# A change to a kernel

A Trainium2 kernel in Tile for eight cores. Each change is traced through the code before it is run; then its result is given, and at the end why.

## The inputs

From the reference program:

~~~python
kernel_name = 'mk_vit_tower_d2_tok_img512_r4_68f498'
~~~

The reference program's inputs, by name, type and shape, before any split over the cores:

~~~text
x: bfloat16 [64, 3, 64, 64]
L0_tok_W: bfloat16 [128, 768]
L0_tok_b: bfloat16 [128]
L0_attn_W_in: bfloat16 [512, 128]
L0_attn_b_in: bfloat16 [512]
L0_attn_W_out: bfloat16 [128, 256]
L0_attn_b_out: bfloat16 [128]
L0_ffn_Wg: bfloat16 [128, 8]
L0_ffn_W1: bfloat16 [8, 128, 128]
L0_ffn_b1: bfloat16 [8, 128]
L0_ffn_W2: bfloat16 [8, 128, 128]
L0_ffn_b2: bfloat16 [8, 128]
L0_ffn_gamma: bfloat16 [8, 128]
L0_ffn_beta: bfloat16 [8, 128]
L1_attn_Wq: bfloat16 [8, 128, 128]
L1_attn_bq: bfloat16 [8, 128]
L1_attn_Wk: bfloat16 [8, 128, 128]
L1_attn_bk: bfloat16 [8, 128]
L1_attn_Wv: bfloat16 [8, 128, 128]
L1_attn_bv: bfloat16 [8, 128]
L1_attn_Wo: bfloat16 [1024, 128]
L1_ffn_gate_w: bfloat16 [8, 128]
L1_ffn_biases: bfloat16 [8]
L1_ffn_w1: bfloat16 [8, 128, 256]
L1_ffn_w3: bfloat16 [8, 128, 256]
L1_ffn_w2: bfloat16 [8, 256, 128]
L1_ffn_sw1: bfloat16 [128, 256]
L1_ffn_sw3: bfloat16 [128, 256]
L1_ffn_sw2: bfloat16 [256, 128]
~~~

## The kernel

This version passes the check below.

~~~python
import math
import concourse.bass as bass
import concourse.tile as tile
from concourse import mybir
BF = mybir.dt.bfloat16
F32 = mybir.dt.float32
ALU = mybir.AluOpType
ACT = mybir.ActivationFunctionType
AX = mybir.AxisListType
PS = bass.MemoryType.PSUM
CORES = ("core_a", "core_b", "hbm")
def input_shard_spec():
    return {
        "x": (CORES, None, None, None),
        "L1_attn_Wq": (CORES, None, None),
        "L1_attn_bq": (CORES, None),
        "L1_attn_Wk": (CORES, None, None),
        "L1_attn_bk": (CORES, None),
        "L1_attn_Wv": (CORES, None, None),
        "L1_attn_bv": (CORES, None),
        "L1_attn_Wo": (CORES, None),
    }
def kernel(tc, ins, outs):
    nc = tc.nc
    ins = {k: v[tuple(slice(None) for _ in v.shape)] for k, v in ins.items()}
    outs = [v[tuple(slice(None) for _ in v.shape)] for v in outs]
    class InOrder:
        def __init__(self, eng):
            self.eng = eng
        def __getattr__(self, name):
            f = getattr(self.eng, name)
            def call(*a, **k):
                r = f(*a, **k)
                return tc.keep_in_program_order(r) if hasattr(r, "ins") else r
            return call
    PE, DVE, SC, GP = InOrder(nc.tensor), InOrder(nc.vector), InOrder(nc.scalar), InOrder(nc.gpsimd)
    from contextlib import ExitStack
    with ExitStack() as es:
        wp = es.enter_context(tc.tile_pool(name="wp", bufs=1))
        sp = es.enter_context(tc.tile_pool(name="sp", bufs=2))
        pres = es.enter_context(tc.tile_pool(name="pres", bufs=1, space=PS))
        ptp = es.enter_context(tc.tile_pool(name="ptp", bufs=2, space=PS))
        pa = es.enter_context(tc.tile_pool(name="pa", bufs=4, space=PS))
        def W(shape, dt, name):
            return wp.tile(shape, dt, name=name)
        MM = lambda out, lhsT, rhs, start=False, stop=False: PE.matmul(
            out, lhsT, rhs, start=start, stop=stop, skip_group_check=True)
        x96 = W([96, 1024], BF, "x96")
        xs = ins["x"].rearrange("b c (i p) w -> (b c i) (p w)", p=16)
        for hh, q in ((0, nc.sync), (1, nc.scalar)):
            q.dma_start(x96[:, hh * 512:(hh + 1) * 512], xs[:, hh * 512:(hh + 1) * 512])
        SC.preload_act_table_set("natural_log_exp_and_others")
        tokW = W([128, 768], BF, "tokW")
        nc.sync.dma_start(tokW[:], ins["L0_tok_W"])
        Win = W([128, 4, 128], BF, "Win")
        nc.sync.dma_start(Win[:], ins["L0_attn_W_in"].rearrange("(c p) d -> p c d", p=128))
        tokb = W([1, 128], BF, "tokb")
        nc.sync.dma_start(tokb[:], ins["L0_tok_b"].unsqueeze(0))
        bin_ = W([1, 512], BF, "bin_")
        nc.sync.dma_start(bin_[:], ins["L0_attn_b_in"].unsqueeze(0))
        Wout = W([128, 256], BF, "Wout")
        nc.sync.dma_start(Wout[:], ins["L0_attn_W_out"])
        bout = W([1, 128], BF, "bout")
        nc.sync.dma_start(bout[:], ins["L0_attn_b_out"].unsqueeze(0))
        qkv = {}
        for n in ("Wq", "Wk", "Wv"):
            t = W([128, 128], BF, n)
            nc.sync.dma_start(t[:], ins["L1_attn_" + n][0])
            qkv[n] = t
        Wo = W([128, 128], BF, "Wo")
        nc.sync.dma_start(Wo[:], ins["L1_attn_Wo"])
        Wg = W([128, 8], BF, "Wg")
        nc.sync.dma_start(Wg[:], ins["L0_ffn_Wg"])
        W1 = W([128, 8, 128], BF, "W1")
        nc.sync.dma_start(W1[:], ins["L0_ffn_W1"].rearrange("e d h -> d e h"))
        W2 = W([128, 8, 128], BF, "W2")
        nc.sync.dma_start(W2[:], ins["L0_ffn_W2"].rearrange("e h d -> h e d"))
        w1 = W([128, 9, 256], BF, "w1")
        nc.sync.dma_start(w1[:, 8, :], ins["L1_ffn_sw1"])
        nc.sync.dma_start(w1[:, 0:8, :], ins["L1_ffn_w1"].rearrange("e d h -> d e h"))
        w3 = W([128, 9, 256], BF, "w3")
        nc.sync.dma_start(w3[:, 8, :], ins["L1_ffn_sw3"])
        nc.sync.dma_start(w3[:, 0:8, :], ins["L1_ffn_w3"].rearrange("e d h -> d e h"))
        w2 = W([128, 9, 2, 128], BF, "w2")
        nc.sync.dma_start(w2[:, 8], ins["L1_ffn_sw2"].rearrange("(h c) d -> h c d", c=2))
        nc.sync.dma_start(w2[:, 0:8], ins["L1_ffn_w2"].rearrange("e (h c) d -> h e c d", c=2))
        def ident(t):
            GP.memset(t[:], 0.0)
            GP.affine_select(out=t[:], in_=t[:], compare_op=ALU.not_equal, fill=1.0, base=0,
                             pattern=[[-1, 128]], channel_multiplier=1)
        idb = W([128, 128], BF, "idb")
        ident(idb)
        idf = W([128, 128], F32, "idf")
        ident(idf)
        zt = W([128, 512], BF, "zt")
        DVE.memset(zt[:], 0.0)
        junk = pres.tile([128, 512], F32, name="junk")
        def warm(n, w=512):
            for _ in range(n):
                MM(junk[:, 0:w], zt[:, 0:128], zt[:, 0:w], start=True, stop=True)
        warm(4)
        warm(1, 320)
        ones = W([1, 256], BF, "ones")
        DVE.memset(ones[:], 1.0)
        nq = W([128, 1], F32, "nq")
        DVE.memset(nq[:], -0.25)
        bqv = W([1, 256], BF, "bqv")
        GP.dma_start(bqv[:, 0:128], ins["L1_attn_bq"])
        GP.dma_start(bqv[:, 128:256], ins["L1_attn_bv"])
        oh = W([8, 8, 128], BF, "oh")
        GP.memset(oh[:], 0.0)
        GP.affine_select(out=oh[:], in_=oh[:], compare_op=ALU.not_equal, fill=1.0, base=0,
                         pattern=[[-1, 8], [0, 128]], channel_multiplier=1)
        b1 = W([8, 128], BF, "b1")
        GP.dma_start(b1[:], ins["L0_ffn_b1"])
        b2 = W([1, 8, 128], BF, "b2")
        GP.dma_start(b2[:], ins["L0_ffn_b2"].unsqueeze(0))
        gam = W([8, 128], BF, "gam")
        GP.dma_start(gam[:], ins["L0_ffn_gamma"])
        bet = W([8, 128], BF, "bet")
        GP.dma_start(bet[:], ins["L0_ffn_beta"])
        gw = W([8, 128], BF, "gw")
        GP.dma_start(gw[:], ins["L1_ffn_gate_w"])
        gbias = W([1, 8], BF, "gbias")
        GP.dma_start(gbias[:], ins["L1_ffn_biases"].unsqueeze(0))
        def transp(srcs, pool=ptp, tag="tp"):
            pt = pool.tile([128, len(srcs), 128], BF, name="pt", tag=tag)
            for i, s in enumerate(srcs):
                PE.transpose(pt[:, i, 0:s.shape[0]], s, idb[0:s.shape[0], 0:s.shape[0]])
            return pt
        xr = W([96, 2, 4, 8, 16], BF, "xr")
        xT = W([128, 2, 3, 128], BF, "xT")
        WT = W([128, 6, 128], BF, "WT")
        xv = x96[:].rearrange("p (h y j z) -> p h j y z", h=2, y=8, j=4)
        res = pres.tile([128, 128], F32, name="res")
        px = []
        for hh in range(2):
            DVE.tensor_copy(xr[:, hh], xv[:, hh])
            px.append(pa.tile([128, 4, 96], BF, name="px", tag="a"))
            for j in range(4):
                PE.transpose(px[hh][:, j, :], xr[:, hh, j].rearrange("p y z -> p (y z)"), idb[0:96, 0:96])
        for hh in range(2):
            d = xT[:, hh].rearrange("p c (b i j) -> p c b i j", b=8, i=4)
            SC.copy(d, px[hh][:].rearrange("p j (b c i) -> p c b i j", b=8, c=3))
        pt = [transp([tokW[:, i * 128:(i + 1) * 128] for i in (3 * h, 3 * h + 1, 3 * h + 2)]) for h in range(2)]
        DVE.tensor_copy(WT[:, 0:3], pt[0][:])
        DVE.tensor_copy(WT[:, 3:6], pt[1][:])
        pwin = transp([Win[:, i, :] for i in range(4)], pa, "a")
        MM(res[:], ones[:, 0:128], tokb[:], start=True)
        for k in range(6):
            MM(res[:], xT[:, k % 2, k // 2, :], WT[:, k, :], stop=(k == 5))
        bin2 = W([1, 512], BF, "bin2")
        DVE.tensor_scalar(bin2[:, 0:256], bin_[:, 0:256], 2.0, None, ALU.mult)
        WinT = W([128, 4, 128], BF, "WinT")
        SC.mul(WinT[:, 0:2], pwin[:, 0:2], 2.0)
        SC.copy(WinT[:, 2:4], pwin[:, 2:4])
        pto = transp([Wout[:, i * 128:(i + 1) * 128] for i in range(2)], pa, "a")
        pqkv = transp([qkv["Wq"][:], qkv["Wk"][:], qkv["Wv"][:]])
        pb = pa.tile([128, 2, 2], BF, name="pb", tag="a")
        PE.transpose(pb[:, 0, 0:1], bqv[:, 0:128], idb[0:1, 0:1])
        PE.transpose(pb[:, 1, 0:1], bqv[:, 128:256], idb[0:1, 0:1])
        RT = 1e5 ** 0.5
        def rsqrt(out, var, bias=0.0):
            l = sp.tile([128, 1], F32, name="lnv")
            SC.activation(l[:], var, ACT.Ln, scale=1e5, bias=1.0)
            SC.activation(out, l[:], ACT.Exp, scale=-0.5, bias=bias)
        def diags(out, col):
            GP.affine_select(out=out[:], in_=col.unsqueeze(2).broadcast_to([128, 8, 128]), compare_op=ALU.is_equal,
                             fill=0.0, base=0, pattern=[[0, 8], [-1, 128]], channel_multiplier=1)
        def layernorm(n, src, want_lo=True):
            st = sp.tile([128, 6], F32, name="st" + n)
            DVE.bn_stats(st[:], src)
            mv = sp.tile([128, 2], F32, name="mv" + n)
            DVE.bn_aggr(mv[:], st[:])
            rs = sp.tile([128, 1], F32, name="rs" + n)
            rsqrt(rs[:], mv[:, 1:2])
            xc = sp.tile([128, 128], F32, name="xc" + n)
            DVE.tensor_scalar(xc[:], src, mv[:, 0:1], RT, ALU.subtract, ALU.mult)
            xh = sp.tile([128, 128], F32, name="xh" + n)
            DVE.tensor_scalar(xh[:], xc[:], rs[:], None, ALU.mult)
            pt = ptp.tile([128, 128], F32, name="ptx", tag="tp")
            PE.transpose(pt[:], xh[:], idf[:])
            hi = sp.tile([128, 128], BF, name="hi" + n)
            DVE.tensor_copy(hi[:], pt[:])
            lo = None
            if want_lo:
                lo = sp.tile([128, 128], BF, name="lo" + n)
                DVE.tensor_sub(lo[:], pt[:], hi[:])
            return hi, lo
        pg = pa.tile([128, 256], F32, name="pg", tag="a")
        ph = pa.tile([128, 256], F32, name="ph", tag="a")
        for c in (2, 3, 0, 1):
            o = (ph if c < 2 else pg)[:, (c % 2) * 128:(c % 2 + 1) * 128]
            MM(o, (bin2 if c < 2 else bin_)[:, c * 128:(c + 1) * 128], ones[:, 0:128], start=(c % 2 == 0))
        MM(ph[:], ones[:, 0:128], ones[:])
        warm(2)
        hi, lo = layernorm("1", res[:])
        SC.preload_act_table_set("exp_and_others")
        WoutT = W([128, 2, 128], F32, "WoutT")
        SC.mul(WoutT[:], pto[:], 0.25)
        for t in (hi, lo):
            for c in range(4):
                o = (ph if c < 2 else pg)[:, (c % 2) * 128:(c % 2 + 1) * 128]
                MM(o, WinT[:, c, :], t[:], stop=(t is lo))
        MM(res[:], ones[:, 0:128], bout[:])
        qkvT = W([128, 3, 128], BF, "qkvT")
        DVE.tensor_copy(qkvT[:], pqkv[:])
        bT = W([128, 2, 1], BF, "bT")
        DVE.tensor_copy(bT[:], pb[:, :, 0:1])
        pAM = pa.tile([128, 258], F32, name="pAM", tag="a")
        MM(pAM[:, 0:128], qkvT[:, 0, :], qkvT[:, 1, :], start=True)
        MM(pAM[:, 128:129], qkvT[:, 1, :], bT[:, 0, :], start=True)
        MM(pAM[:, 129:257], qkvT[:, 2, :], Wo[:], start=True)
        MM(pAM[:, 257:258], Wo[:], bT[:, 1, :], start=True, stop=True)
        th = sp.tile([128, 256], F32, name="th")
        SC.activation(th[:], ph[:], ACT.Tanh, scale=0.25, bias=nq[:])
        tg = sp.tile([128, 256], F32, name="tg")
        SC.activation(tg[:], pg[:], ACT.Tanh, scale=0.5)
        ga = sp.tile([128, 256], F32, name="ga")
        SC.activation(ga[:], tg[:], ACT.Copy, scale=-0.5, bias=0.5)
        GP.memset(ga[:, 0:256:16], 0.0)
        mineA = W([128, 258], BF, "mineA")
        SC.mul(mineA[:, 0:129], pAM[:, 0:129], 128.0 ** -0.5)
        SC.copy(mineA[:, 129:258], pAM[:, 129:258])
        SC.preload_act_table_set("natural_log_exp_and_others")
        pH = [pa.tile([128, 4, 128], F32, name="pH", tag="a") for _ in range(2)]
        u = sp.tile([128, 256], F32, name="u")
        gb = sp.tile([128, 256], F32, name="gb")
        H = [sp.tile([128, 128], F32, name="H%d" % c) for c in range(2)]
        sl = [slice(0, 128), slice(128, 256)]
        for c in range(2):
            DVE.scalar_tensor_tensor(u[:, sl[c]], th[:, sl[c]], 1.0, ph[:, sl[c]], ALU.add, ALU.max)
        for c in range(2):
            DVE.scalar_tensor_tensor(gb[:, sl[c]], tg[:, sl[c]], 1.0, u[:, sl[c]], ALU.add, ALU.mult)
        for i in range(2):
            MM(pH[i][:], b1[:], oh[:, 4 * i:4 * i + 4, :], start=True)
        warm(4)
        for c in range(2):
            DVE.tensor_tensor_scan(H[c][:], ga[:, sl[c]], gb[:, sl[c]], 0.0, ALU.mult, ALU.add)
            MM(res[:], H[c][:], WoutT[:, c, :], stop=(c == 1))
        bmask = W([128, 8, 16], BF, "bmask")
        GP.memset(bmask[:], 1.0)
        GP.affine_select(out=bmask[:], in_=bmask[:], compare_op=ALU.is_ge, fill=0.0, base=0,
                         pattern=[[-16, 8], [0, 16]], channel_multiplier=1)
        GP.affine_select(out=bmask[:], in_=bmask[:], compare_op=ALU.is_ge, fill=0.0, base=15,
                         pattern=[[16, 8], [0, 16]], channel_multiplier=-1)
        allA = W([128, 8, 258], BF, "allA")
        with tc.collective(replica_groups=[list(range(8))], shared_outs=[allA[:]], sems=1) as cc:
            (recv,) = cc.sems
            cc.remote_dma_broadcast_einops(allA[:], mineA[:], remote_sem=recv, repeat="R p f -> S p R f")
            cc.wait_inc(recv, 16, acquire=[allA[:]])
        pY = [pa.tile([128, 4, 128], F32, name="pY", tag="a") for _ in range(2)]
        for i in range(2):
            MM(pY[i][:], ones[:, 0:128], b2[:, 4 * i:4 * i + 4, :], start=True)
        warm(3)
        hi, lo = layernorm("2", res[:])
        pl = ptp.tile([128, 8], F32, name="pl", tag="tp")
        for e in range(8):
            MM(pH[e // 4][:, e % 4, :], W1[:, e, :], hi[:], stop=True)
            if e == 1:
                MM(pl[:], hi[:], Wg[:], start=True)
            if e == 3:
                MM(pl[:], lo[:], Wg[:], stop=True)
        hT = [W([128, 4, 128], BF, "hT%d" % i) for i in range(2)]
        for i in range(2):
            SC.activation(hT[i][:], pH[i][:], ACT.Relu)
        lg = sp.tile([128, 8], F32, name="lg")
        DVE.tensor_copy(lg[:], pl[:])
        mx = sp.tile([128, 8], F32, name="mx")
        DVE.max(mx[:], lg[:])
        o = [sp.tile([128, 8], BF, name="o%d" % k) for k in range(2)]
        for k in range(2):
            DVE.tensor_tensor(o[k][:], lg[:], mx[:, k:k + 1].broadcast_to([128, 8]), ALU.is_equal)
        o1f = sp.tile([128, 8], F32, name="o1f")
        DVE.tensor_tensor(o1f[:], lg[:], mx[:, 1:2].broadcast_to([128, 8]), ALU.is_equal)
        dm = sp.tile([128, 1], F32, name="dm")
        DVE.tensor_sub(dm[:], mx[:, 1:2], mx[:, 0:1])
        od = [W([128, 8, 128], BF, "od%d" % k) for k in range(2)]
        diags(od[0], o[0][:])
        def od1(e):
            DVE.tensor_scalar(od[1][:, e, :], idb[:], o1f[:, e:e + 1], None, ALU.mult)
        for e in range(4):
            od1(e)
        for e in range(8):
            MM(pY[e // 4][:, e % 4], hT[e // 4][:, e % 4], W2[:, e, :], stop=True)
        pn = ptp.tile([8, 2, 128], BF, name="pn", tag="tp")
        for k in range(2):
            PE.transpose(pn[:, k, :], o[k][:], idb[:])
        warm(3)
        ed = sp.tile([128, 1], F32, name="ed")
        SC.activation(ed[:], dm[:], ACT.Exp)
        ls = sp.tile([128, 1], F32, name="ls")
        SC.activation(ls[:], ed[:], ACT.Ln, bias=1.0)
        YE = [W([128, 4, 128], BF, "YE%d" % i) for i in range(2)]
        SC.copy(YE[0][:], pY[0][:])
        lng = sp.tile([128, 2], F32, name="lng")
        LR = 0.5 * math.log(1e5)
        DVE.tensor_scalar(lng[:, 0:1], ls[:], -1.0, LR, ALU.mult, ALU.add)
        DVE.tensor_scalar(lng[:, 1:2], dm[:], ls[:], LR, ALU.subtract, ALU.add)
        for e in range(4, 7):
            od1(e)
        g = sp.tile([128, 2], F32, name="g")
        SC.activation(g[:], lng[:], ACT.Exp)
        SC.copy(YE[1][:], pY[1][:])
        od1(7)
        oT = sp.tile([8, 2, 128], BF, name="oT")
        DVE.tensor_copy(oT[:], pn[:])
        c0 = sp.tile([128, 8], F32, name="c0")
        DVE.tensor_scalar(c0[:], o[0][:], g[:, 0:1], None, ALU.mult)
        oc = sp.tile([128, 8], BF, name="oc")
        DVE.scalar_tensor_tensor(oc[:], o[1][:], g[:, 1:2], c0[:], ALU.mult, ALU.add)
        py = [pa.tile([128, 128], F32, name="py", tag="a") for _ in range(2)]
        for e in range(8):
            MM(py[0][:], od[0][:, e, :], YE[e // 4][:, e % 4], start=(e == 0), stop=(e == 7))
        pGB = ptp.tile([128, 2, 128], F32, name="pGB", tag="tp")
        for k in range(2):
            MM(pGB[:, k, :], oT[:, k, :], gam[:], start=(k == 0), stop=(k == 1))
        GB = sp.tile([128, 2, 128], F32, name="GB")
        SC.copy(GB[:], pGB[:])
        pc = ptp.tile([8, 128], BF, name="pc", tag="tp")
        PE.transpose(pc[:], oc[:], idb[:])
        oTc = sp.tile([8, 128], BF, name="oTc")
        SC.mul(oTc[:], pc[:], 1.0 / RT)
        pgw = ptp.tile([128, 8], BF, name="pgw", tag="tp")
        PE.transpose(pgw[:], gw[:], idb[0:8, 0:8])
        gwT = W([128, 8], BF, "gwT")
        SC.copy(gwT[:], pgw[:])
        for e in range(8):
            MM(py[1][:], od[1][:, e, :], YE[e // 4][:, e % 4], start=(e == 0), stop=(e == 7))
            if e == 5:
                MM(res[:], oTc[:], bet[:])
        w = [sp.tile([128, 128], F32, name="w2k") for _ in range(2)]
        mv = [sp.tile([128, 2], F32, name="mv2k") for _ in range(2)]
        a2 = [sp.tile([128, 1], F32, name="a2k") for _ in range(2)]
        def slot_stats(k):
            st = sp.tile([128, 6], F32, name="st2k")
            DVE.bn_stats(st[:], py[k][:])
            DVE.bn_aggr(mv[k][:], st[:])
            rsqrt(a2[k][:], mv[k][:, 1:2], lng[:, k:k + 1])
        def slot_w(k):
            DVE.scalar_tensor_tensor(w[k][:], py[k][:], mv[k][:, 0:1], GB[:, k, :], ALU.subtract, ALU.mult)
        slot_stats(0)
        kbm = W([128, 8], BF, "kbm")
        DVE.tensor_copy(kbm[:], allA[:, :, 128])
        slot_w(0)
        mbs = sp.tile([128, 1], F32, name="mbs")
        DVE.reduce_sum(mbs[:], allA[:, :, 257], AX.X)
        mbd = sp.tile([128, 128], BF, name="mbd")
        DVE.tensor_copy(mbd[:], mbs[:].broadcast_to([128, 128]))
        slot_stats(1)
        slot_w(1)
        hA = sp.tile([128, 128], F32, name="hA")
        DVE.scalar_tensor_tensor(hA[:], w[0][:], a2[0][:], res[:], ALU.mult, ALU.add)
        h2 = sp.tile([128, 128], F32, name="h2")
        DVE.scalar_tensor_tensor(h2[:], w[1][:], a2[1][:], hA[:], ALU.mult, ALU.add)
        pk = ptp.tile([8, 128], BF, name="pk", tag="tp")
        PE.transpose(pk[:], kbm[:], idb[:])
        kbr = W([8, 128], BF, "kbr")
        SC.copy(kbr[:], pk[:])
        pG = [pa.tile([128, 2, 128], F32, name="pG", tag="a") for _ in range(4)]
        for i in range(4):
            MM(pG[i][:], kbr[:], oh[:, 2 * i:2 * i + 2, :], start=True)
        warm(3)
        MM(res[:], idf[:], h2[:], start=True)
        MM(res[:], mbd[:], idb[:])
        warm(3)
        hi, _ = layernorm("3", h2[:], want_lo=False)
        GT = W([128, 8, 8, 16], BF, "GT")
        for i in range(8):
            MM(pG[i // 2][:, i % 2, :], allA[:, i, 0:128], hi[:], stop=True)
        for i in range(4):
            d = GT[:, :, i * 2:(i + 1) * 2, :].rearrange("p b h q -> p h b q")
            (SC.copy if i % 2 == 0 else DVE.tensor_copy)(d, pG[i][:].rearrange("p h (b q) -> p h b q", b=8))
        Vm = W([128, 8, 128], BF, "Vm")
        pS = ptp.tile([128, 8, 16], F32, name="pS", tag="tp")
        for b in range(8):
            MM(pS[:, b, :], GT[:, b].rearrange("p h q -> p (h q)"), hi[:, b * 16:(b + 1) * 16], start=True, stop=True)
        pV = [pa.tile([128, 4, 128], F32, name="pV", tag="a") for _ in range(2)]
        for hf in range(2):
            MM(pV[hf][:], hi[:], allA[:, hf * 4:(hf + 1) * 4, 129:257], start=True, stop=True)
        warm(4)
        m8 = sp.tile([128, 8], F32, name="m8")
        DVE.reduce_max(m8[:], pS[:], AX.X)
        Sm = sp.tile([128, 8, 16], F32, name="Sm")
        DVE.tensor_sub(Sm[:], pS[:], m8[:].unsqueeze(2).broadcast_to([128, 8, 16]))
        Ex = sp.tile([128, 8, 16], F32, name="Ex")
        SC.activation(Ex[:], Sm[:], ACT.Exp)
        for hf in range(2):
            SC.copy(Vm[:, hf * 4:(hf + 1) * 4, :], pV[hf][:])
        s8 = sp.tile([128, 8], F32, name="s8")
        DVE.reduce_sum(s8[:], Ex[:], AX.X)
        r8 = sp.tile([128, 8], F32, name="r8")
        DVE.reciprocal(r8[:], s8[:])
        P = sp.tile([128, 8, 16], BF, name="P")
        DVE.tensor_mul(P[:], Ex[:], r8[:].unsqueeze(2).broadcast_to([128, 8, 16]))
        pT = ptp.tile([128, 8, 16], BF, name="pT", tag="tp")
        PE.transpose(pT[:].rearrange("p h q -> p (h q)"), P[:].rearrange("p b k -> p (b k)"), idb[:])
        PT = [W([128, 4, 8, 16], BF, "PT%d" % i) for i in range(2)]
        for i in range(2):
            DVE.tensor_mul(PT[i][:], pT[:, 4 * i:4 * i + 4, :].unsqueeze(2).broadcast_to([128, 4, 8, 16]),
                           bmask[:].unsqueeze(1).broadcast_to([128, 4, 8, 16]))
        for h in range(8):
            MM(res[:], PT[h // 4][:, h % 4].rearrange("p b q -> p (b q)"), Vm[:, h, :], stop=(h == 7))
        warm(5)
        hi, lo = layernorm("4", res[:])
        SC.preload_act_table_set("silu_and_others")
        dg = W([128, 8, 128], BF, "dg")
        EX = [[8], [0, 1], [2, 3], [4, 5], [6, 7]]
        U, V, S, HH, PY, Y = {}, {}, {}, {}, {}, {}
        def up(q):
            n = len(EX[q])
            t = pa.tile([128, 2, 2, 128], F32, name="pu", tag="a")
            U[q] = t[:, 0:n]
            if q == 0:
                V[q] = t[:, 1:2]
            else:
                t = pa.tile([128, 2, 2, 128], F32, name="pv", tag="a")
                V[q] = t[:]
            for wt, po in ((w1, U[q]), (w3, V[q])):
                for i, e in enumerate(EX[q]):
                    for c in range(2):
                        MM(po[:, i, c, :], wt[:, e, c:256:2], hi[:], start=True, stop=True)
        def silu(q):
            S[q] = sp.tile([128, 2, 2, 128], BF, name="su")
            SC.activation(S[q][:, 0:len(EX[q])], U[q], ACT.Silu)
        def gate(q):
            n = len(EX[q])
            HH[q] = sp.tile([128, 2, 2, 128], BF, name="hh")
            DVE.tensor_mul(HH[q][:, 0:n], S[q][:, 0:n], V[q])
        def down(q):
            if q:
                PY[q] = ptp.tile([128, 2, 128], F32, name="pyq", tag="tp")
            for i, e in enumerate(EX[q]):
                for c in range(2):
                    if q == 0:
                        MM(res[:], HH[q][:, i, c, :], w2[:, e, c, :], stop=(c == 1))
                    else:
                        MM(PY[q][:, i, :], HH[q][:, i, c, :], w2[:, e, c, :], start=(c == 0), stop=(c == 1))
        def out(q):
            for i, e in enumerate(EX[q]):
                MM(res[:], dg[:, e, :], Y[q][:, i, :])
        def evac(q, f):
            Y[q] = W([128, 2, 128], BF, "Y%d" % q)
            f(Y[q][:], PY[q][:])
        def tiny(n, w=1, dt=F32):
            return sp.tile([128, w], dt, name=n)
        up(1)
        silu(1)
        pl = ptp.tile([128, 16], F32, name="pl4", tag="tp")
        MM(pl[:, 8:16], ones[:, 0:128], gbias[:], start=True)
        for t in (hi, lo):
            MM(pl[:, 8:16], t[:], gwT[:], stop=(t is lo))
        MM(pl[:, 0:8], hi[:], gwT[:], start=True)
        MM(pl[:, 0:8], lo[:], gwT[:], stop=True)
        lg = tiny("lg4", 16)
        up(2)
        silu(2)
        gate(1)
        DVE.tensor_copy(lg[:], pl[:])
        mx = tiny("mx4", 8)
        DVE.max(mx[:], lg[:, 0:8])
        mb = tiny("mb4", 8)
        DVE.max(mb[:], lg[:, 8:16])
        t2 = tiny("t2", 2)
        SC.activation(t2[:], mx[:, 0:2], ACT.Tanh, scale=0.5)
        down(1)
        up(3)
        silu(3)
        o4 = sp.tile([128, 2, 8], F32, name="o4")
        DVE.tensor_tensor(o4[:], lg[:, 8:16].unsqueeze(1).broadcast_to([128, 2, 8]),
                          mb[:, 0:2].unsqueeze(2).broadcast_to([128, 2, 8]), ALU.is_equal)
        gate(2)
        tp = tiny("tp2", 2)
        DVE.tensor_scalar(tp[:], t2[:], 1.0, 1e-20, ALU.add, ALU.max)
        ct = sp.tile([128, 2, 8], F32, name="ct")
        DVE.tensor_mul(ct[:], o4[:], tp[:].unsqueeze(2).broadcast_to([128, 2, 8]))
        sm = tiny("sm")
        DVE.tensor_add(sm[:], tp[:, 0:1], tp[:, 1:2])
        cu = tiny("cu", 8)
        DVE.tensor_add(cu[:], ct[:, 0, :], ct[:, 1, :])
        rc = tiny("rc")
        DVE.reciprocal(rc[:], sm[:])
        evac(1, SC.copy)
        down(2)
        up(4)
        silu(4)
        gate(3)
        cw = tiny("cw", 8, BF)
        DVE.tensor_scalar(cw[:], cu[:], rc[:], None, ALU.mult)
        diags(dg, cw[:])
        evac(2, SC.copy)
        down(3)
        up(0)
        silu(0)
        gate(4)
        evac(3, SC.copy)
        gate(0)
        down(4)
        out(1)
        out(2)
        evac(4, SC.copy)
        out(3)
        out(4)
        down(0)
        fin = W([128, 128], BF, "fin")
        SC.copy(fin[:], res[:])
        every = W([64, 8, 2, 128], BF, "every")
        with tc.collective(replica_groups=[list(range(8))], shared_outs=[every[:]], sems=1) as cc:
            (recv,) = cc.sems
            cc.remote_dma_broadcast_einops(every[:], fin[:], remote_sem=recv, repeat="R (q s) f -> S q R s f", sizes={"s": 2})
            cc.wait_inc(recv, 16, acquire=[every[:]])
        nc.sync.dma_start(outs[0].rearrange("b n d -> (b n) d").rearrange("(r p s) d -> p r s d", p=64, s=2), every[:])
~~~

## The check

Each version is built for the chip and then run in the instruction-level simulator with its race detector on. The run must end, and the outputs must be finite and agree with the reference within bounds. A version can fail by a data race, a semaphore race, a deadlock, NaN or inf, wrong values, a read of memory that it has not written, or a refusal by the build. The simulator fills memory that was never written with NaN and refuses most reads of bytes that still belong to an earlier tile. Tile gives a tile its slot at its first write; tiles of one tag take their slots in the order in which the code first writes them, while other ready work may be reordered; a deadlock over slots is found when the kernel is built.

## Change 1, to the kernel above

~~~diff
--- before.py
+++ after.py
@@ -47,15 +47,14 @@
             out, lhsT, rhs, start=start, stop=stop, skip_group_check=True)
         x96 = W([96, 1024], BF, "x96")
         xs = ins["x"].rearrange("b c (i p) w -> (b c i) (p w)", p=16)
-        for hh, q in ((0, nc.sync), (1, nc.scalar)):
-            q.dma_start(x96[:, hh * 512:(hh + 1) * 512], xs[:, hh * 512:(hh + 1) * 512])
+        nc.sync.dma_start(x96[:], xs)
+        tokW = W([128, 768], BF, "tokW")
+        nc.scalar.dma_start(tokW[:], ins["L0_tok_W"])
         SC.preload_act_table_set("natural_log_exp_and_others")
-        tokW = W([128, 768], BF, "tokW")
-        nc.sync.dma_start(tokW[:], ins["L0_tok_W"])
+        tokb = W([1, 128], BF, "tokb")
+        nc.sync.dma_start(tokb[:], ins["L0_tok_b"].unsqueeze(0))
         Win = W([128, 4, 128], BF, "Win")
         nc.sync.dma_start(Win[:], ins["L0_attn_W_in"].rearrange("(c p) d -> p c d", p=128))
-        tokb = W([1, 128], BF, "tokb")
-        nc.sync.dma_start(tokb[:], ins["L0_tok_b"].unsqueeze(0))
         bin_ = W([1, 512], BF, "bin_")
         nc.sync.dma_start(bin_[:], ins["L0_attn_b_in"].unsqueeze(0))
         Wout = W([128, 256], BF, "Wout")
@@ -78,12 +77,6 @@
         w1 = W([128, 9, 256], BF, "w1")
         nc.sync.dma_start(w1[:, 8, :], ins["L1_ffn_sw1"])
         nc.sync.dma_start(w1[:, 0:8, :], ins["L1_ffn_w1"].rearrange("e d h -> d e h"))
-        w3 = W([128, 9, 256], BF, "w3")
-        nc.sync.dma_start(w3[:, 8, :], ins["L1_ffn_sw3"])
-        nc.sync.dma_start(w3[:, 0:8, :], ins["L1_ffn_w3"].rearrange("e d h -> d e h"))
-        w2 = W([128, 9, 2, 128], BF, "w2")
-        nc.sync.dma_start(w2[:, 8], ins["L1_ffn_sw2"].rearrange("(h c) d -> h c d", c=2))
-        nc.sync.dma_start(w2[:, 0:8], ins["L1_ffn_w2"].rearrange("e (h c) d -> h e c d", c=2))
         def ident(t):
             GP.memset(t[:], 0.0)
             GP.affine_select(out=t[:], in_=t[:], compare_op=ALU.not_equal, fill=1.0, base=0,
@@ -104,6 +97,8 @@
         DVE.memset(ones[:], 1.0)
         nq = W([128, 1], F32, "nq")
         DVE.memset(nq[:], -0.25)
+        ga = W([128, 256], F32, "ga")
+        DVE.memset(ga[:], 0.0)
         bqv = W([1, 256], BF, "bqv")
         GP.dma_start(bqv[:, 0:128], ins["L1_attn_bq"])
         GP.dma_start(bqv[:, 128:256], ins["L1_attn_bv"])
@@ -145,8 +140,8 @@
         pt = [transp([tokW[:, i * 128:(i + 1) * 128] for i in (3 * h, 3 * h + 1, 3 * h + 2)]) for h in range(2)]
         DVE.tensor_copy(WT[:, 0:3], pt[0][:])
         DVE.tensor_copy(WT[:, 3:6], pt[1][:])
+        MM(res[:], ones[:, 0:128], tokb[:], start=True)
         pwin = transp([Win[:, i, :] for i in range(4)], pa, "a")
-        MM(res[:], ones[:, 0:128], tokb[:], start=True)
         for k in range(6):
             MM(res[:], xT[:, k % 2, k // 2, :], WT[:, k, :], stop=(k == 5))
         bin2 = W([1, 512], BF, "bin2")
@@ -155,10 +150,6 @@
         SC.mul(WinT[:, 0:2], pwin[:, 0:2], 2.0)
         SC.copy(WinT[:, 2:4], pwin[:, 2:4])
         pto = transp([Wout[:, i * 128:(i + 1) * 128] for i in range(2)], pa, "a")
-        pqkv = transp([qkv["Wq"][:], qkv["Wk"][:], qkv["Wv"][:]])
-        pb = pa.tile([128, 2, 2], BF, name="pb", tag="a")
-        PE.transpose(pb[:, 0, 0:1], bqv[:, 0:128], idb[0:1, 0:1])
-        PE.transpose(pb[:, 1, 0:1], bqv[:, 128:256], idb[0:1, 0:1])
         RT = 1e5 ** 0.5
         def rsqrt(out, var, bias=0.0):
             l = sp.tile([128, 1], F32, name="lnv")
@@ -203,6 +194,10 @@
                 o = (ph if c < 2 else pg)[:, (c % 2) * 128:(c % 2 + 1) * 128]
                 MM(o, WinT[:, c, :], t[:], stop=(t is lo))
         MM(res[:], ones[:, 0:128], bout[:])
+        pqkv = transp([qkv["Wq"][:], qkv["Wk"][:], qkv["Wv"][:]])
+        pb = ptp.tile([128, 2, 2], BF, name="pb", tag="tp")
+        PE.transpose(pb[:, 0, 0:1], bqv[:, 0:128], idb[0:1, 0:1])
+        PE.transpose(pb[:, 1, 0:1], bqv[:, 128:256], idb[0:1, 0:1])
         qkvT = W([128, 3, 128], BF, "qkvT")
         DVE.tensor_copy(qkvT[:], pqkv[:])
         bT = W([128, 2, 1], BF, "bT")
@@ -216,12 +211,18 @@
         SC.activation(th[:], ph[:], ACT.Tanh, scale=0.25, bias=nq[:])
         tg = sp.tile([128, 256], F32, name="tg")
         SC.activation(tg[:], pg[:], ACT.Tanh, scale=0.5)
-        ga = sp.tile([128, 256], F32, name="ga")
-        SC.activation(ga[:], tg[:], ACT.Copy, scale=-0.5, bias=0.5)
-        GP.memset(ga[:, 0:256:16], 0.0)
+        SC.activation(ga[:].rearrange("p (s t) -> p s t", t=16)[:, :, 1:], tg[:].rearrange("p (s t) -> p s t", t=16)[:, :, 1:],
+                      ACT.Copy, scale=-0.5, bias=0.5)
         mineA = W([128, 258], BF, "mineA")
         SC.mul(mineA[:, 0:129], pAM[:, 0:129], 128.0 ** -0.5)
         SC.copy(mineA[:, 129:258], pAM[:, 129:258])
+        w3 = W([128, 9, 256], BF, "w3")
+        GP.tensor_copy(w3[:, 8, 0:1], mineA[:, 257:258])
+        nc.sync.dma_start(w3[:, 8, :], ins["L1_ffn_sw3"])
+        nc.sync.dma_start(w3[:, 0:8, :], ins["L1_ffn_w3"].rearrange("e d h -> d e h"))
+        w2 = W([128, 9, 2, 128], BF, "w2")
+        nc.sync.dma_start(w2[:, 8], ins["L1_ffn_sw2"].rearrange("(h c) d -> h c d", c=2))
+        nc.sync.dma_start(w2[:, 0:8], ins["L1_ffn_w2"].rearrange("e (h c) d -> h e c d", c=2))
         SC.preload_act_table_set("natural_log_exp_and_others")
         pH = [pa.tile([128, 4, 128], F32, name="pH", tag="a") for _ in range(2)]
         u = sp.tile([128, 256], F32, name="u")
@@ -289,19 +290,19 @@
         warm(3)
         ed = sp.tile([128, 1], F32, name="ed")
         SC.activation(ed[:], dm[:], ACT.Exp)
+        YE = [W([128, 4, 128], BF, "YE%d" % i) for i in range(2)]
+        SC.copy(YE[0][:], pY[0][:])
         ls = sp.tile([128, 1], F32, name="ls")
         SC.activation(ls[:], ed[:], ACT.Ln, bias=1.0)
-        YE = [W([128, 4, 128], BF, "YE%d" % i) for i in range(2)]
-        SC.copy(YE[0][:], pY[0][:])
         lng = sp.tile([128, 2], F32, name="lng")
         LR = 0.5 * math.log(1e5)
         DVE.tensor_scalar(lng[:, 0:1], ls[:], -1.0, LR, ALU.mult, ALU.add)
         DVE.tensor_scalar(lng[:, 1:2], dm[:], ls[:], LR, ALU.subtract, ALU.add)
         for e in range(4, 7):
             od1(e)
+        SC.copy(YE[1][:], pY[1][:])
         g = sp.tile([128, 2], F32, name="g")
         SC.activation(g[:], lng[:], ACT.Exp)
-        SC.copy(YE[1][:], pY[1][:])
         od1(7)
         oT = sp.tile([8, 2, 128], BF, name="oT")
         DVE.tensor_copy(oT[:], pn[:])
@@ -317,18 +318,13 @@
             MM(pGB[:, k, :], oT[:, k, :], gam[:], start=(k == 0), stop=(k == 1))
         GB = sp.tile([128, 2, 128], F32, name="GB")
         SC.copy(GB[:], pGB[:])
+        for e in range(8):
+            MM(py[1][:], od[1][:, e, :], YE[e // 4][:, e % 4], start=(e == 0), stop=(e == 7))
         pc = ptp.tile([8, 128], BF, name="pc", tag="tp")
         PE.transpose(pc[:], oc[:], idb[:])
         oTc = sp.tile([8, 128], BF, name="oTc")
-        SC.mul(oTc[:], pc[:], 1.0 / RT)
-        pgw = ptp.tile([128, 8], BF, name="pgw", tag="tp")
-        PE.transpose(pgw[:], gw[:], idb[0:8, 0:8])
-        gwT = W([128, 8], BF, "gwT")
-        SC.copy(gwT[:], pgw[:])
-        for e in range(8):
-            MM(py[1][:], od[1][:, e, :], YE[e // 4][:, e % 4], start=(e == 0), stop=(e == 7))
-            if e == 5:
-                MM(res[:], oTc[:], bet[:])
+        warm(2)
+        MM(res[:], oTc[:], bet[:])
         w = [sp.tile([128, 128], F32, name="w2k") for _ in range(2)]
         mv = [sp.tile([128, 2], F32, name="mv2k") for _ in range(2)]
         a2 = [sp.tile([128, 1], F32, name="a2k") for _ in range(2)]
@@ -342,6 +338,11 @@
         slot_stats(0)
         kbm = W([128, 8], BF, "kbm")
         DVE.tensor_copy(kbm[:], allA[:, :, 128])
+        SC.mul(oTc[:], pc[:], 1.0 / RT)
+        pk = ptp.tile([8, 128], BF, name="pk", tag="tp")
+        PE.transpose(pk[:], kbm[:], idb[:])
+        pgw = ptp.tile([128, 8], BF, name="pgw", tag="tp")
+        PE.transpose(pgw[:], gw[:], idb[0:8, 0:8])
         slot_w(0)
         mbs = sp.tile([128, 1], F32, name="mbs")
         DVE.reduce_sum(mbs[:], allA[:, :, 257], AX.X)
@@ -353,17 +354,17 @@
         DVE.scalar_tensor_tensor(hA[:], w[0][:], a2[0][:], res[:], ALU.mult, ALU.add)
         h2 = sp.tile([128, 128], F32, name="h2")
         DVE.scalar_tensor_tensor(h2[:], w[1][:], a2[1][:], hA[:], ALU.mult, ALU.add)
-        pk = ptp.tile([8, 128], BF, name="pk", tag="tp")
-        PE.transpose(pk[:], kbm[:], idb[:])
         kbr = W([8, 128], BF, "kbr")
         SC.copy(kbr[:], pk[:])
+        gwT = W([128, 8], BF, "gwT")
+        SC.copy(gwT[:], pgw[:])
         pG = [pa.tile([128, 2, 128], F32, name="pG", tag="a") for _ in range(4)]
         for i in range(4):
             MM(pG[i][:], kbr[:], oh[:, 2 * i:2 * i + 2, :], start=True)
-        warm(3)
+        warm(2)
         MM(res[:], idf[:], h2[:], start=True)
         MM(res[:], mbd[:], idb[:])
-        warm(3)
+        warm(1)
         hi, _ = layernorm("3", h2[:], want_lo=False)
         GT = W([128, 8, 8, 16], BF, "GT")
         for i in range(8):
@@ -407,19 +408,19 @@
         dg = W([128, 8, 128], BF, "dg")
         EX = [[8], [0, 1], [2, 3], [4, 5], [6, 7]]
         U, V, S, HH, PY, Y = {}, {}, {}, {}, {}, {}
-        def up(q):
-            n = len(EX[q])
+        def up_u(q):
             t = pa.tile([128, 2, 2, 128], F32, name="pu", tag="a")
-            U[q] = t[:, 0:n]
-            if q == 0:
-                V[q] = t[:, 1:2]
-            else:
-                t = pa.tile([128, 2, 2, 128], F32, name="pv", tag="a")
-                V[q] = t[:]
-            for wt, po in ((w1, U[q]), (w3, V[q])):
-                for i, e in enumerate(EX[q]):
-                    for c in range(2):
-                        MM(po[:, i, c, :], wt[:, e, c:256:2], hi[:], start=True, stop=True)
+            U[q] = t[:, 0:len(EX[q])]
+            V[q] = t[:, 1:2]
+            up(w1, U[q], q)
+        def up_v(q):
+            if q:
+                V[q] = pa.tile([128, 2, 2, 128], F32, name="pv", tag="a")[:]
+            up(w3, V[q], q)
+        def up(wt, po, q):
+            for i, e in enumerate(EX[q]):
+                for c in range(2):
+                    MM(po[:, i, c, :], wt[:, e, c:256:2], hi[:], start=True, stop=True)
         def silu(q):
             S[q] = sp.tile([128, 2, 2, 128], BF, name="su")
             SC.activation(S[q][:, 0:len(EX[q])], U[q], ACT.Silu)
@@ -444,64 +445,66 @@
             f(Y[q][:], PY[q][:])
         def tiny(n, w=1, dt=F32):
             return sp.tile([128, w], dt, name=n)
-        up(1)
+        up_u(1)
         silu(1)
+        up_v(1)
+        up_u(2)
+        silu(2)
         pl = ptp.tile([128, 16], F32, name="pl4", tag="tp")
-        MM(pl[:, 8:16], ones[:, 0:128], gbias[:], start=True)
         for t in (hi, lo):
-            MM(pl[:, 8:16], t[:], gwT[:], stop=(t is lo))
-        MM(pl[:, 0:8], hi[:], gwT[:], start=True)
-        MM(pl[:, 0:8], lo[:], gwT[:], stop=True)
+            MM(pl[:, 0:8], t[:], gwT[:], start=(t is hi))
+            MM(pl[:, 8:16], t[:], gwT[:])
+        MM(pl[:, 8:16], ones[:, 0:128], gbias[:], stop=True)
+        up_v(2)
+        gate(1)
         lg = tiny("lg4", 16)
-        up(2)
-        silu(2)
-        gate(1)
         DVE.tensor_copy(lg[:], pl[:])
         mx = tiny("mx4", 8)
         DVE.max(mx[:], lg[:, 0:8])
         mb = tiny("mb4", 8)
         DVE.max(mb[:], lg[:, 8:16])
+        up_u(3)
         t2 = tiny("t2", 2)
         SC.activation(t2[:], mx[:, 0:2], ACT.Tanh, scale=0.5)
-        down(1)
-        up(3)
         silu(3)
         o4 = sp.tile([128, 2, 8], F32, name="o4")
         DVE.tensor_tensor(o4[:], lg[:, 8:16].unsqueeze(1).broadcast_to([128, 2, 8]),
-                          mb[:, 0:2].unsqueeze(2).broadcast_to([128, 2, 8]), ALU.is_equal)
+                         mb[:, 0:2].unsqueeze(2).broadcast_to([128, 2, 8]), ALU.is_equal)
+        up_v(3)
+        down(1)
         gate(2)
         tp = tiny("tp2", 2)
-        DVE.tensor_scalar(tp[:], t2[:], 1.0, 1e-20, ALU.add, ALU.max)
+        GP.tensor_scalar(tp[:], t2[:], 1.0, 1e-20, ALU.add, ALU.max)
         ct = sp.tile([128, 2, 8], F32, name="ct")
-        DVE.tensor_mul(ct[:], o4[:], tp[:].unsqueeze(2).broadcast_to([128, 2, 8]))
+        GP.tensor_tensor(ct[:], o4[:], tp[:].unsqueeze(2).broadcast_to([128, 2, 8]), ALU.mult)
         sm = tiny("sm")
-        DVE.tensor_add(sm[:], tp[:, 0:1], tp[:, 1:2])
+        GP.tensor_tensor(sm[:], tp[:, 0:1], tp[:, 1:2], ALU.add)
         cu = tiny("cu", 8)
-        DVE.tensor_add(cu[:], ct[:, 0, :], ct[:, 1, :])
-        rc = tiny("rc")
-        DVE.reciprocal(rc[:], sm[:])
+        GP.tensor_tensor(cu[:], ct[:, 0, :], ct[:, 1, :], ALU.add)
+        cw = tiny("cw", 8, BF)
+        GP.tensor_scalar(cw[:], cu[:], sm[:], None, ALU.divide)
+        diags(dg, cw[:])
+        up_u(4)
+        silu(4)
         evac(1, SC.copy)
+        up_v(4)
         down(2)
-        up(4)
-        silu(4)
         gate(3)
-        cw = tiny("cw", 8, BF)
-        DVE.tensor_scalar(cw[:], cu[:], rc[:], None, ALU.mult)
-        diags(dg, cw[:])
+        up_u(0)
+        up_v(0)
+        silu(0)
         evac(2, SC.copy)
+        gate(4)
         down(3)
-        up(0)
-        silu(0)
-        gate(4)
         evac(3, SC.copy)
         gate(0)
-        down(4)
         out(1)
         out(2)
+        down(4)
         evac(4, SC.copy)
         out(3)
+        down(0)
         out(4)
-        down(0)
         fin = W([128, 128], BF, "fin")
         SC.copy(fin[:], res[:])
         every = W([64, 8, 2, 128], BF, "every")
~~~

### Trace

1. The hunks in order.
 - Loads: `x96` comes in one DMA on sync, `tokW` goes to the scalar queue, and `tokb` moves ahead of `Win`.
 - The `w3` and `w2` loads move to after `mineA`, with `GP.tensor_copy(w3[:, 8, 0:1], mineA[:, 257:258])` in front.
 - `ga` moves from `sp` to `wp`, zeroed by DVE; the ACT Copy writes only columns 1..15 of each 16.
 - The `tokb` matmul into `res` moves ahead of `pwin`.
 - `pqkv` and `pb` move after the `bout` matmul; `pb` goes from tag "a" to tag "tp".
 - `ls`, `g` and the `YE` copies swap places on ACT.
 - `py[1]`, `pc`, `oTc`, `pgw` and `pk` are reordered, and `warm` counts change.
 - `up` is split into `up_u` and `up_v`, the `pl4` group is reordered, and the gate arithmetic moves to GpSimd with `ALU.divide`.
 - The tail order of `down`, `out` and `evac` changes.

2. Loads. `x96[:]` is [96,1024] and `xs` is (b c i) = 96 rows by (p w), the same extent as the two halves together. The later readers `xv[:, hh]` still cover bytes that this DMA writes. `tokW` and `tokb` keep their names and shapes, and each is written before its first transpose or matmul. Closed.

3. Does the copy into `w3[:, 8, 0:1]` corrupt w3? The following `nc.sync.dma_start(w3[:, 8, :], ins["L1_ffn_sw3"])` writes the same element later, and Tile orders the write after write. Both operands are in SBUF, so GpSimd may touch them. `w3` is first read in `up_v(1)`, much later. The copy only delays the load.

4. `ga`: the memset leaves 0 at columns 0, 16, ..., 240, and `[:, :, 1:]` of the view (16 groups of 16) writes the other 240. This matches the old `GP.memset(ga[:, 0:256:16], 0.0)`. The scan reads `ga[:, sl[c]]` after both. Closed.

5. Slots of tag "tp" (2) in the front part: `pt[0]` slot 0, `pt[1]` slot 1, `ptx` of layernorm 1 slot 0 after the copy into `WT[:, 0:3]`, `pqkv` slot 1 after `WT[:, 3:6]`. `pb` needs slot 0 after the DVE reads of `ptx` (hi, then lo). On DVE those come before `qkvT` and `bT`, so nothing circles. Tag "a" (4): `px0`, `px1`, `pwin`, `pto`, then `pg`, `ph`, `pAM`, `pH0`, `pH1`. Their predecessors end at the `xT` copies, the WinT copies, `WoutT` and the tanh reads, all on ACT ahead of what depends on them. `pY0` and `pY1` wait for the last reads of `ph` (DVE `u`) and `pAM` (the `mineA` copies), both earlier. Closed.

6. The `tokb` matmul still opens `res` with `start=True` before the six accumulating matmuls. `pwin` lies in another tile, so the bits of `res` are not cleared between. Closed.

7. ACT order around `YE`: `ed`, `YE[0]`, `ls`, then `YE[1]`, `g`. `YE[1]` reads `pY[1]`, finished by the `W2` matmuls; `g` needs `lng` from DVE, which needs `ls`. No circle.

8. The reordered block. The new text, in program order, is:
 `PE.transpose(pc[:], oc[:], idb[:])`
 `oTc = sp.tile([8, 128], BF, name="oTc")`
 `warm(2)`
 `MM(res[:], oTc[:], bet[:])`
 then the `w`, `mv`, `a2` tiles, `slot_stats(0)`, `kbm`, and only then `SC.mul(oTc[:], pc[:], 1.0 / RT)`.
 Question: who writes `oTc` before the matmul reads it? The old writer stood directly after the tile() call and ahead of the matmul; the diff removes it there and re-adds it below `DVE.tensor_copy(kbm[:], allA[:, :, 128])`. No other line names `oTc`, and the tile is made once, so no earlier write of that tag exists either.

9. Could the dependency tracker put the multiplication first? Dependencies follow traced accesses: the matmul's read is recorded first, so the later `SC.mul` becomes a write after a read and has to wait for the matmul, not the other way round. The matmul therefore takes [8,128] stationary values from a tile that nothing has written and that has no slot from a first write. No schedule can repair this, because the only edge between the two instructions points the wrong way. Had the bytes been used, an unwritten NaN would go into all of `res`, and `hA` would add it. The read itself is the earlier event.

10. Slots "tp" after this: `pl`, `pn`, `pGB`, `pc`, `pk`, `pgw`, `ptx`. `pk` needs `pGB` released by the `GB` copy; `pgw` needs `pc` released by `SC.mul`, which ACT issues after `slot_stats(0)`, whose inputs come from `py[0]`. `ptx` needs `pk` read by `kbr`, ahead on ACT. No circle here.

11. `pl4`: `pl[:, 0:8]` with `start=True` clears the bits of its bank over all written quadrants, so the first `pl[:, 8:16]` matmul without start overwrites, and the lo and bias matmuls add. There is one start in the bank, which fits the Trainium skill's PSUM page on two groups sharing a bank. Closed.

12. Gate arithmetic on GpSimd: `t2`, `o4`, `tp`, `ct`, `sm`, `cu` and `cw` all lie in SBUF, so the ban on PSUM operands is not met. `sm` is at least 2e-20, so the division is finite.

13. Tail slots: "a" runs pu1, pv1, pu2, pv2, then pu3 after `silu(1)`, pv3 after `gate(1)` or `silu(2)` and pu4 after the other of these, pv4 after `gate(2)` or `silu(3)` and pu0 after the other of these; all precede their users. "tp": pl4, PY1, PY2 after `lg`, PY3 after evac 1, PY4 after evac 2. `hh` has two slots: `gate(3)` after `down(1)`, `gate(4)` after `down(2)`, `gate(0)` after `down(3)`, each traced earlier. `U[0]` and `V[0]` are halves 0 and 1 of one tile. Closed.

14. Weighing: one fault, certain on every schedule: `MM(res[:], oTc[:], bet[:])` reads `oTc` before its only writer. The forecast is a read of never-written memory, met before any NaN in the outputs could be judged. A refusal during the build over the slotless tile is the lesser alternative.

Verdict before the run: it reads memory that it has not written, or goes out of bounds (chance of passing: 3 in 100).

### Result

The version was refused by the build.

~~~text
AssertionError: tensor_scalar on nc.gpsimd: op0=divide and op1=bypass must each be one of bypass, add, subtract, mult, max, min, is_equal, is_gt, is_ge, is_le, is_lt, the Pool engine's TENSOR_SCALAR op set (neuron-cc: NCC_IXCG966 "Instruction engine check failed (Pool)"; a bit-vector op pair is a Vector-engine-only form there, NCC_IBIR766). not_equal and the bit-vector ops run on nc.vector.tensor_scalar; divide, pow, mod and abs_max on neither engine's tensor_scalar
~~~

## Trying a fix

The message refuses `op0=divide` on `nc.gpsimd`; `op1=bypass` is the `None` operand. The change set this off with `GP.tensor_scalar(cw[:], cu[:], sm[:], None, ALU.divide)`. Its other gate arithmetic on GpSimd uses only add, max and mult; step 12 checked memory spaces and finiteness but not the operation set. A repair must supply the quotient without divide: DVE takes the reciprocal of `sm`, and GpSimd multiplies `cu` by it, which keeps `cw` on GpSimd. The message also names no Vector `tensor_scalar` divide as a way out. The build stopped before the fault of step 8 could show: `oTc` is read by the `bet` matmul ahead of its only writer, `SC.mul`. That matmul must follow the writer and precede the `hA` read of `res`.

~~~diff
--- before.py
+++ after.py
@@ -325,5 +325,4 @@
         oTc = sp.tile([8, 128], BF, name="oTc")
         warm(2)
-        MM(res[:], oTc[:], bet[:])
         w = [sp.tile([128, 128], F32, name="w2k") for _ in range(2)]
         mv = [sp.tile([128, 2], F32, name="mv2k") for _ in range(2)]
@@ -340,4 +339,5 @@
         DVE.tensor_copy(kbm[:], allA[:, :, 128])
         SC.mul(oTc[:], pc[:], 1.0 / RT)
+        MM(res[:], oTc[:], bet[:])
         pk = ptp.tile([8, 128], BF, name="pk", tag="tp")
         PE.transpose(pk[:], kbm[:], idb[:])
@@ -483,5 +483,7 @@
         GP.tensor_tensor(cu[:], ct[:, 0, :], ct[:, 1, :], ALU.add)
         cw = tiny("cw", 8, BF)
-        GP.tensor_scalar(cw[:], cu[:], sm[:], None, ALU.divide)
+        rc = tiny("rc")
+        DVE.reciprocal(rc[:], sm[:])
+        GP.tensor_scalar(cw[:], cu[:], rc[:], None, ALU.mult)
         diags(dg, cw[:])
         up_u(4)
~~~

Mult is in the printed Pool set, and the reciprocal is the call that the passing kernel used. DVE now waits for `sm` before `gate(3)`, but `sm` needs only `t2` and `o4`, both earlier, so no circle forms. The moved matmul waits for ACT, whose `slot_stats(0)` work needs only finished `py[0]`, and `hA` still reads `res` later. The remaining risk is a further fault in the many moved lines that the refusal hid. Chance of passing: 84 in 100.

The patched version passed the check.

The pass confirms that the reciprocal and multiplication are accepted and that the moved `bet` matmul gives right values; the patched version was not run on a chip. Both faults are cured, though no run tested either hunk alone. The ACT work of `slot_stats(0)` reads `lng[:, 0:1]` as well as what comes from `py[0]`; DVE writes it earlier, so the conclusion stands. The quotient's first half returns to DVE, which waits there for `sm`. The matmul holds the `pk` transpose behind `SC.mul`; after the `pgw` transpose, which waits for that instruction's slot release anyway, would also do.

## Why change 1 failed

The rule comes from the build's assertion: each operation of a `tensor_scalar` must be one that the engine's form accepts, and the build tests this before any simulation. Moving the instruction to VectorE would not have helped: the message allows divide in neither engine's `tensor_scalar`. The lines were safe before the change because they paired `DVE.reciprocal(rc[:], sm[:])` with `ALU.mult`.

For `oTc` the rule is program order: a write traced after a read waits for that read and cannot supply its data. Its failure was never run; the patched version does not have it.

On a chip. The build refuses this version, so no program exists and nothing reaches a chip.

The trace in hindsight. Step 12 left out the deciding question. It tested two things about the gate arithmetic: that the tiles lie in SBUF, and "`sm` is at least 2e-20, so the division is finite". It never asked whether the operation is legal on GpSimd. The printed kernel gave cause to ask: it used `DVE.reciprocal` followed by `ALU.mult`, and had no `ALU.divide` anywhere.

Steps 8 and 9 found a real ordering fault in `oTc`, and the patched version moves that matmul. Step 14 then counted it as the one fault, which was false: the divide was a second. Its forecast of a read of never-written memory was also wrong, and the build refusal that it held possible was over the tile, not over an operation. A check made by the build comes before any run.

To carry over. When arithmetic moves to another engine, or is merged into one instruction on any engine, check each `ALU` operation against what that engine's form of the instruction accepts, besides its memory and value range. A build refusal over an operation is met before the simulator can find a read of unwritten data in the same version.
